# Moving the K up-projection of the second block's attention to another PSUM bank, with the waits that share that bank

A Trainium2 kernel in raw Bass, reviewed for correctness before it was run.

## The reference

~~~python
import numpy as np
import jax
import jax.numpy as jnp
def _softmax(x, axis=-1):
    return jax.nn.softmax(x, axis=axis)
def _gelu(x):
    return jax.nn.gelu(x, approximate=True)
def _silu(x):
    return jax.nn.silu(x)
def _sigmoid(x):
    return jax.nn.sigmoid(x)
def _layernorm(x, axis=-1, eps=1e-05):
    m = jnp.mean(x, axis=axis, keepdims=True)
    v = jnp.var(x, axis=axis, keepdims=True)
    return (x - m) / jnp.sqrt(v + eps)
def _scatter_add(tgt, idx, src, axis=0):
    return tgt.at[idx].add(src)
def _segment_sum(src, seg, n):
    return jax.ops.segment_sum(src, seg, n)
kernel_name = 'mk_prb_d2_jaxref_r8_78e25d'
def setup_inputs(seed: int=0):
    np.random.seed(seed)
    _w = jnp.asarray
    def _L0_attn_setup():
        import jax, jax.numpy as jnp
        import numpy as np
        D = 256
        key = jax.random.key(seed)
        ks = jax.random.split(key, 5)
        scale = 1.0 / np.sqrt(D)
        x = jax.random.normal(ks[0], (4, 512, D), dtype=jnp.float32)
        Wq = jax.random.normal(ks[1], (D, D), dtype=jnp.float32) * scale
        Wk = jax.random.normal(ks[2], (D, D), dtype=jnp.float32) * scale
        Wv = jax.random.normal(ks[3], (D, D), dtype=jnp.float32) * scale
        Wo = jax.random.normal(ks[4], (D, D), dtype=jnp.float32) * scale
        return {'x': x, 'Wq': Wq, 'Wk': Wk, 'Wv': Wv, 'Wo': Wo}
    _L0_attn_in = _L0_attn_setup()
    def _L0_ffn_setup():
        import jax, jax.numpy as jnp
        import numpy as np
        HIDDEN = 256
        N_EXPERTS = 8
        N_SHARED = 2
        TOP_K = 2
        MOE_FF = 176
        SHARED_FF = N_SHARED * MOE_FF
        SCALE = 2.5
        BATCH, SEQ = (2, 128)
        key = jax.random.key(seed)
        ks = jax.random.split(key, 8)
        s = 0.02
        return {'hidden_states': jax.random.normal(ks[0], (BATCH, SEQ, HIDDEN), jnp.float32), 'gate_w': jax.random.normal(ks[1], (N_EXPERTS, HIDDEN), jnp.float32) * s, 'shared_wg': jax.random.normal(ks[2], (SHARED_FF, HIDDEN), jnp.float32) * s, 'shared_wu': jax.random.normal(ks[3], (SHARED_FF, HIDDEN), jnp.float32) * s, 'shared_wd': jax.random.normal(ks[4], (HIDDEN, SHARED_FF), jnp.float32) * s, 'exp_wg': jax.random.normal(ks[5], (N_EXPERTS, MOE_FF, HIDDEN), jnp.float32) * s, 'exp_wu': jax.random.normal(ks[6], (N_EXPERTS, MOE_FF, HIDDEN), jnp.float32) * s, 'exp_wd': jax.random.normal(ks[7], (N_EXPERTS, HIDDEN, MOE_FF), jnp.float32) * s}
    _L0_ffn_in = _L0_ffn_setup()
    def _L1_attn_setup():
        import jax, jax.numpy as jnp
        import numpy as np
        D_MODEL = 256
        N_HEADS = 16
        D_HEAD = D_MODEL // N_HEADS
        D_Q = D_MODEL // 3
        D_KV = D_MODEL // 2
        D_QK_N = D_HEAD // 2
        D_QK_R = D_HEAD // 2
        EPS = 1e-05
        def _layernorm(x, g, b):
            mu = jnp.mean(x, axis=-1, keepdims=True)
            var = jnp.var(x, axis=-1, keepdims=True)
            return (x - mu) * jax.lax.rsqrt(var + EPS) * g + b
        def _rotary(x):
            d = x.shape[-1]
            inv_freq = (1.0 / 10000.0) ** (jnp.arange(0, d, 2, dtype=jnp.float32) / d)
            t = jnp.arange(x.shape[1], dtype=jnp.float32)
            freqs = t[:, None] * inv_freq[None, :]
            cos = jnp.cos(freqs)[None, :, None, :]
            sin = jnp.sin(freqs)[None, :, None, :]
            x1, x2 = jnp.split(x, 2, axis=3)
            return jnp.concatenate([x1 * cos + x2 * sin, -x1 * sin + x2 * cos], axis=3)
        key = jax.random.key(seed)
        ks = jax.random.split(key, 16)
        s = 0.02
        inp = {'x': jax.random.normal(ks[0], (2, 256, D_MODEL), dtype=jnp.float32), 'W_d_q': jax.random.normal(ks[1], (D_Q, D_MODEL), dtype=jnp.float32) * s, 'b_d_q': jnp.zeros((D_Q,), jnp.float32), 'q_norm_g': jnp.ones((D_Q,), jnp.float32), 'q_norm_b': jnp.zeros((D_Q,), jnp.float32), 'W_u_q': jax.random.normal(ks[2], (D_MODEL, D_Q), dtype=jnp.float32) * s, 'b_u_q': jnp.zeros((D_MODEL,), jnp.float32), 'W_d_kv': jax.random.normal(ks[3], (D_KV + D_QK_R, D_MODEL), dtype=jnp.float32) * s, 'b_d_kv': jnp.zeros((D_KV + D_QK_R,), jnp.float32), 'kv_norm_g': jnp.ones((D_KV,), jnp.float32), 'kv_norm_b': jnp.zeros((D_KV,), jnp.float32), 'W_u_kv': jax.random.normal(ks[4], (D_MODEL + N_HEADS * D_QK_N, D_KV), dtype=jnp.float32) * s, 'b_u_kv': jnp.zeros((D_MODEL + N_HEADS * D_QK_N,), jnp.float32), 'W_o': jax.random.normal(ks[5], (D_MODEL, D_MODEL), dtype=jnp.float32) * s, 'b_o': jnp.zeros((D_MODEL,), jnp.float32)}
        return inp
    _L1_attn_in = _L1_attn_setup()
    def _L1_ffn_setup():
        import jax, jax.numpy as jnp
        import numpy as np
        BLOCK_SIZE = 32
        HIDDEN_SIZE = 256
        MLP_DIM = 2048
        NVFP4_LUT = jnp.array([0.0, 0.5, 1.0, 1.5, 2.0, 3.0, 4.0, 6.0, 0.0, -0.5, -1.0, -1.5, -2.0, -3.0, -4.0, -6.0], dtype=jnp.float32)
        def dequant_nvfp4(W_packed, scales, block=BLOCK_SIZE):
            N = W_packed.shape[0]
            low = W_packed & 15
            high = W_packed >> 4 & 15
            idx = jnp.stack([low, high], axis=-1).reshape(N, -1)
            vals = NVFP4_LUT[idx]
            K = vals.shape[1]
            vals = vals.reshape(N, K // block, block) * scales[:, :, None]
            return vals.reshape(N, K)
        key = jax.random.key(seed)
        ks = jax.random.split(key, 7)
        x = jax.random.normal(ks[0], (4, 32, HIDDEN_SIZE), dtype=jnp.float32)
        gate_W_packed = jax.random.randint(ks[1], (MLP_DIM, HIDDEN_SIZE // 2), 0, 32, dtype=jnp.int32)
        gate_scales = jax.random.uniform(ks[2], (MLP_DIM, HIDDEN_SIZE // BLOCK_SIZE), dtype=jnp.float32) * 0.1 + 0.001
        up_W_packed = jax.random.randint(ks[3], (MLP_DIM, HIDDEN_SIZE // 2), 0, 32, dtype=jnp.int32)
        up_scales = jax.random.uniform(ks[4], (MLP_DIM, HIDDEN_SIZE // BLOCK_SIZE), dtype=jnp.float32) * 0.1 + 0.001
        down_W_packed = jax.random.randint(ks[5], (HIDDEN_SIZE, MLP_DIM // 2), 0, 32, dtype=jnp.int32)
        down_scales = jax.random.uniform(ks[6], (HIDDEN_SIZE, MLP_DIM // BLOCK_SIZE), dtype=jnp.float32) * 0.1 + 0.001
        return {'x': x, 'gate_W_packed': gate_W_packed, 'gate_scales': gate_scales, 'up_W_packed': up_W_packed, 'up_scales': up_scales, 'down_W_packed': down_W_packed, 'down_scales': down_scales}
    _L1_ffn_in = _L1_ffn_setup()
    _d = {'L0_attn_x': _L0_attn_in['x'], 'L0_attn_Wq': _L0_attn_in['Wq'], 'L0_attn_Wk': _L0_attn_in['Wk'], 'L0_attn_Wv': _L0_attn_in['Wv'], 'L0_attn_Wo': _L0_attn_in['Wo'], 'L0_ffn_gate_w': _L0_ffn_in['gate_w'], 'L0_ffn_shared_wg': _L0_ffn_in['shared_wg'], 'L0_ffn_shared_wu': _L0_ffn_in['shared_wu'], 'L0_ffn_shared_wd': _L0_ffn_in['shared_wd'], 'L0_ffn_exp_wg': _L0_ffn_in['exp_wg'], 'L0_ffn_exp_wu': _L0_ffn_in['exp_wu'], 'L0_ffn_exp_wd': _L0_ffn_in['exp_wd'], 'L1_attn_W_d_q': _L1_attn_in['W_d_q'], 'L1_attn_b_d_q': _L1_attn_in['b_d_q'], 'L1_attn_q_norm_g': _L1_attn_in['q_norm_g'], 'L1_attn_q_norm_b': _L1_attn_in['q_norm_b'], 'L1_attn_W_u_q': _L1_attn_in['W_u_q'], 'L1_attn_b_u_q': _L1_attn_in['b_u_q'], 'L1_attn_W_d_kv': _L1_attn_in['W_d_kv'], 'L1_attn_b_d_kv': _L1_attn_in['b_d_kv'], 'L1_attn_kv_norm_g': _L1_attn_in['kv_norm_g'], 'L1_attn_kv_norm_b': _L1_attn_in['kv_norm_b'], 'L1_attn_W_u_kv': _L1_attn_in['W_u_kv'], 'L1_attn_b_u_kv': _L1_attn_in['b_u_kv'], 'L1_attn_W_o': _L1_attn_in['W_o'], 'L1_attn_b_o': _L1_attn_in['b_o'], 'L1_ffn_gate_W_packed': _L1_ffn_in['gate_W_packed'], 'L1_ffn_gate_scales': _L1_ffn_in['gate_scales'], 'L1_ffn_up_W_packed': _L1_ffn_in['up_W_packed'], 'L1_ffn_up_scales': _L1_ffn_in['up_scales'], 'L1_ffn_down_W_packed': _L1_ffn_in['down_W_packed'], 'L1_ffn_down_scales': _L1_ffn_in['down_scales']}
    _x0 = _d['L0_attn_x']
    _d['L0_attn_x'] = jax.random.normal(jax.random.fold_in(jax.random.key(seed), 1), (8, 256, 256), dtype=_x0.dtype)
    del _x0
    return _d
def reference(L0_attn_x, L0_attn_Wq, L0_attn_Wk, L0_attn_Wv, L0_attn_Wo, L0_ffn_gate_w, L0_ffn_shared_wg, L0_ffn_shared_wu, L0_ffn_shared_wd, L0_ffn_exp_wg, L0_ffn_exp_wu, L0_ffn_exp_wd, L1_attn_W_d_q, L1_attn_b_d_q, L1_attn_q_norm_g, L1_attn_q_norm_b, L1_attn_W_u_q, L1_attn_b_u_q, L1_attn_W_d_kv, L1_attn_b_d_kv, L1_attn_kv_norm_g, L1_attn_kv_norm_b, L1_attn_W_u_kv, L1_attn_b_u_kv, L1_attn_W_o, L1_attn_b_o, L1_ffn_gate_W_packed, L1_ffn_gate_scales, L1_ffn_up_W_packed, L1_ffn_up_scales, L1_ffn_down_W_packed, L1_ffn_down_scales):
    def _L0_attn_ref(x, Wq, Wk, Wv, Wo):
        import jax, jax.numpy as jnp
        import numpy as np
        D = 256
        q = jnp.einsum('bsd,ed->bse', x, Wq)
        k = jnp.einsum('bsd,ed->bse', x, Wk)
        v = jnp.einsum('bsd,ed->bse', x, Wv)
        seq = x.shape[-2]
        denom = jnp.sqrt(jnp.float32(x.shape[-1])) / seq
        kvt = jnp.cumsum(k * v, axis=-2) * denom
        vhat = q * kvt
        return jnp.einsum('bse,fe->bsf', vhat, Wo)
    def _L0_ffn_ref(hidden_states, gate_w, shared_wg, shared_wu, shared_wd, exp_wg, exp_wu, exp_wd):
        import jax, jax.numpy as jnp
        import numpy as np
        HIDDEN = 256
        N_EXPERTS = 8
        N_SHARED = 2
        TOP_K = 2
        MOE_FF = 176
        SHARED_FF = N_SHARED * MOE_FF
        SCALE = 2.5
        BATCH, SEQ = (2, 128)
        B, S, D = hidden_states.shape
        T = B * S
        xf = hidden_states.reshape(T, D)
        scores = jax.nn.sigmoid(xf @ gate_w.T)
        topk_w, topk_idx = jax.lax.top_k(scores, TOP_K)
        topk_w = topk_w / (topk_w.sum(axis=-1, keepdims=True) + 1e-20)
        topk_w = topk_w * SCALE
        shared_out = jax.nn.silu(xf @ shared_wg.T) * (xf @ shared_wu.T) @ shared_wd.T
        h = jax.nn.silu(jnp.einsum('td,efd->etf', xf, exp_wg)) * jnp.einsum('td,efd->etf', xf, exp_wu)
        all_out = jnp.einsum('etf,edf->etd', h, exp_wd)
        picked = all_out[topk_idx, jnp.arange(T)[:, None]]
        routed_out = (topk_w[..., None] * picked).sum(axis=1)
        return (shared_out + routed_out).reshape(B, S, D)
    def _L1_attn_ref(x, W_d_q, b_d_q, q_norm_g, q_norm_b, W_u_q, b_u_q, W_d_kv, b_d_kv, kv_norm_g, kv_norm_b, W_u_kv, b_u_kv, W_o, b_o):
        import jax, jax.numpy as jnp
        import numpy as np
        D_MODEL = 256
        N_HEADS = 16
        D_HEAD = D_MODEL // N_HEADS
        D_Q = D_MODEL // 3
        D_KV = D_MODEL // 2
        D_QK_N = D_HEAD // 2
        D_QK_R = D_HEAD // 2
        EPS = 1e-05
        def _layernorm(x, g, b):
            mu = jnp.mean(x, axis=-1, keepdims=True)
            var = jnp.var(x, axis=-1, keepdims=True)
            return (x - mu) * jax.lax.rsqrt(var + EPS) * g + b
        def _rotary(x):
            d = x.shape[-1]
            inv_freq = (1.0 / 10000.0) ** (jnp.arange(0, d, 2, dtype=jnp.float32) / d)
            t = jnp.arange(x.shape[1], dtype=jnp.float32)
            freqs = t[:, None] * inv_freq[None, :]
            cos = jnp.cos(freqs)[None, :, None, :]
            sin = jnp.sin(freqs)[None, :, None, :]
            x1, x2 = jnp.split(x, 2, axis=3)
            return jnp.concatenate([x1 * cos + x2 * sin, -x1 * sin + x2 * cos], axis=3)
        B, T, C = x.shape
        H, dh, dqn, dqr, dkv = (N_HEADS, D_HEAD, D_QK_N, D_QK_R, D_KV)
        c_q = _layernorm(x @ W_d_q.T + b_d_q, q_norm_g, q_norm_b)
        q = (c_q @ W_u_q.T + b_u_q).reshape(B, T, H, dh).transpose(0, 2, 1, 3)
        q_n, q_r = (q[..., :dqn], q[..., dqn:])
        q_r = _rotary(q_r)
        c_kv = x @ W_d_kv.T + b_d_kv
        kv_n = _layernorm(c_kv[..., :dkv], kv_norm_g, kv_norm_b)
        k_r = c_kv[..., dkv:]
        kv = (kv_n @ W_u_kv.T + b_u_kv).reshape(B, T, H, dh + dqn).transpose(0, 2, 1, 3)
        k_n, v = (kv[..., :dqn], kv[..., dqn:])
        k_r = k_r.reshape(B, T, 1, dqr).transpose(0, 2, 1, 3)
        k_r = _rotary(k_r)
        k_r = jnp.broadcast_to(k_r, (B, H, T, dqr))
        q_full = jnp.concatenate([q_n, q_r], axis=-1)
        k_full = jnp.concatenate([k_n, k_r], axis=-1)
        scale = 1.0 / np.sqrt(dh)
        scores = jnp.einsum('bhqd,bhkd->bhqk', q_full, k_full) * scale
        causal = jnp.tril(jnp.ones((T, T), dtype=bool))
        scores = jnp.where(causal[None, None], scores, -jnp.inf)
        probs = jax.nn.softmax(scores, axis=-1)
        y = jnp.einsum('bhqk,bhkd->bhqd', probs, v)
        y = y.transpose(0, 2, 1, 3).reshape(B, T, C)
        return y @ W_o.T + b_o
    def _L1_ffn_ref(x, gate_W_packed, gate_scales, up_W_packed, up_scales, down_W_packed, down_scales):
        import jax, jax.numpy as jnp
        import numpy as np
        BLOCK_SIZE = 32
        HIDDEN_SIZE = 256
        MLP_DIM = 2048
        NVFP4_LUT = jnp.array([0.0, 0.5, 1.0, 1.5, 2.0, 3.0, 4.0, 6.0, 0.0, -0.5, -1.0, -1.5, -2.0, -3.0, -4.0, -6.0], dtype=jnp.float32)
        def dequant_nvfp4(W_packed, scales, block=BLOCK_SIZE):
            N = W_packed.shape[0]
            low = W_packed & 15
            high = W_packed >> 4 & 15
            idx = jnp.stack([low, high], axis=-1).reshape(N, -1)
            vals = NVFP4_LUT[idx]
            K = vals.shape[1]
            vals = vals.reshape(N, K // block, block) * scales[:, :, None]
            return vals.reshape(N, K)
        B, S, H = x.shape
        xt = x.reshape(B * S, H)
        Wg = dequant_nvfp4(gate_W_packed, gate_scales)
        Wu = dequant_nvfp4(up_W_packed, up_scales)
        Wd = dequant_nvfp4(down_W_packed, down_scales)
        gate = jnp.einsum('th,nh->tn', xt, Wg)
        up = jnp.einsum('th,nh->tn', xt, Wu)
        gelu = jnp.tanh(0.7978845608028654 * (gate + 0.044715 * gate ** 3)) * gate * 0.5 + gate * 0.5
        inter = gelu * up
        out = jnp.einsum('tn,hn->th', inter, Wd)
        return out.reshape(B, S, H)
    x = L0_attn_x
    xn = _layernorm(x, axis=-1)
    x = x + _L0_attn_ref(xn, L0_attn_Wq, L0_attn_Wk, L0_attn_Wv, L0_attn_Wo) + _L0_ffn_ref(xn, L0_ffn_gate_w, L0_ffn_shared_wg, L0_ffn_shared_wu, L0_ffn_shared_wd, L0_ffn_exp_wg, L0_ffn_exp_wu, L0_ffn_exp_wd)
    xn = _layernorm(x, axis=-1)
    x = x + _L1_attn_ref(xn, L1_attn_W_d_q, L1_attn_b_d_q, L1_attn_q_norm_g, L1_attn_q_norm_b, L1_attn_W_u_q, L1_attn_b_u_q, L1_attn_W_d_kv, L1_attn_b_d_kv, L1_attn_kv_norm_g, L1_attn_kv_norm_b, L1_attn_W_u_kv, L1_attn_b_u_kv, L1_attn_W_o, L1_attn_b_o) + _L1_ffn_ref(xn, L1_ffn_gate_W_packed, L1_ffn_gate_scales, L1_ffn_up_W_packed, L1_ffn_up_scales, L1_ffn_down_W_packed, L1_ffn_down_scales)
    return x
_drawn_inputs = setup_inputs
def setup_inputs(seed=0):
    import zlib
    import numpy as np
    out = dict(_drawn_inputs(seed))
    spreads = {'L1_attn_b_d_q': (0.0, 0.8),
     'L1_attn_q_norm_g': (1.0, 0.6),
     'L1_attn_q_norm_b': (0.0, 0.8),
     'L1_attn_b_u_q': (0.0, 0.8),
     'L1_attn_b_d_kv': (0.0, 0.8),
     'L1_attn_kv_norm_g': (1.0, 0.6),
     'L1_attn_kv_norm_b': (0.0, 0.8),
     'L1_attn_b_u_kv': (0.0, 0.8),
     'L1_attn_b_o': (0.0, 0.8)}
    factors = {'L1_attn_W_d_q': 8.0,
     'L1_attn_W_u_q': 8.0,
     'L1_attn_W_d_kv': 8.0,
     'L1_attn_W_u_kv': 8.0,
     'L1_attn_W_o': 8.0}
    for name, (base, spread) in spreads.items():
        noise = np.random.default_rng([zlib.crc32(name.encode()), seed]).standard_normal(out[name].shape)
        drawn = base * np.exp(spread * noise) if base else spread * noise
        out[name] = jnp.asarray(drawn.astype(out[name].dtype))
    for name, factor in factors.items():
        out[name] = (out[name] * factor).astype(out[name].dtype)
    return out
~~~

## The kernel before

This version passed the check below.

Parts that the change does not touch are left out, as marked.

~~~python
from contextlib import ExitStack
import concourse.bass as bass
from concourse import mybir
F32 = mybir.dt.float32
F32R = mybir.dt.float32r
BF16 = mybir.dt.bfloat16
F16 = mybir.dt.float16
I32 = mybir.dt.int32
U16 = mybir.dt.uint16
U32 = mybir.dt.uint32
ALU = mybir.AluOpType
ACT = mybir.ActivationFunctionType
AX = mybir.AxisListType
P = 128
D = 256
KD = D // P
BATCHES, SEQ = 8, 256
TOKENS = BATCHES * SEQ
NT = 512
G = TOKENS // NT
EPS = 1e-5
E_FF, N_EXP, SH_FF = 176, 8, 352
T0 = 3
ST_M = [128, 128, SH_FF - 256]
SU_W = SH_FF + N_EXP
HALVES, HG = 2, 2
TT = HG * NT // P
TILES = 23
PAIRS = (TILES + 1) // 2
LOWEST = [0] * 8 + [1] * 8 + [2] * 2 + [3, 4, 5, 6, 7]
ROWS = TILES * P
E_CH = E_FF // 2
E_COLS = 2 * 2 * E_FF + 2 * D
ROUTE_SCALE = 2.5
DENOM = float(D) ** 0.5 / SEQ
MLP = 2048
T1 = MLP // P
H, DH, DN, DR = 16, 16, 8, 8
D_Q, D_KV = D // 3, D // 2
C_W = D_Q + D_KV + DR
SCALE = float(DH) ** -0.5
SLOT = 6 * DH
MASKED = -1e30
Q_SLOTS = ((0, 1, 4), (2, 3), (5,))
K_SLOTS = ((0, 2, 5), (1, 3), (4,))
FILLS = (0, 1, 4, 5, 6, 7, 2, 3, 8, 9, 10, 11)
D_QR = D_Q + DR
C_BK, C_BQ, C_COS, C_SIN = 4, 6, 10, 12
COLS = 14
O_QKV = 3 * KD * D
O_O = 0
O_SG = O_O + KD * D
O_SU = O_SG + KD * SH_FF
O_SD = O_SU + KD * SU_W
O_E = O_SD + T0 * D
W0_COLS = O_E + N_EXP * E_COLS
PIECES0 = [(0, 896), (896, O_SD), (O_SD, O_E)] + [(O_E + e * E_COLS, O_E + (e + 1) * E_COLS) for e in range(N_EXP)]
R_MASK = P
R_DESC = R_MASK + N_EXP * TT
R_START = R_DESC + N_EXP
R_COLS = R_START + 24
ROUTE_STEPS = 31
ROUND = float(2 ** 23 + P - 1)
W4_BLOCK = 6 * 512
W4_LOADS = ((8, 12, 18), (12, 18, 21), (18, 24, 23))
A_DN = 0
A_UQ = A_DN + KD * 256
A_UKV = A_UQ + D
A_O = A_UKV + 2 * D
WA_COLS = A_O + KD * D
NS = 4
STAGE = E_COLS
EARLY, TURN_W = 13, 15
WARM = 5
FLIGHT = 4
QW = 512
NQ = 3 * MLP // QW
# ... lines 78 to 80 left out
IN_PLACE = 4
NP = 6
NE = 4
def transformer_blocks(nc, xT, xtok, w0, wa, turn_w, biasc, biasv, cols, spread_c, bo, ones_c, ident_c, identb_c,
                       mask_c, ones_rows, route_c, qs4, x1s, w4s, xs0, xs1, ys0, ys1, out):
    ctx = ExitStack()
    with ctx:
        def sb(name, shape, dt, where=ctx):
            return where.enter_context(nc.sbuf_tensor(name, shape, dt))
        def sem(name):
            return ctx.enter_context(nc.semaphore(name))
# ... lines 92 to 193 left out
        qp = sb("qp", [P, 3, KD, SEQ], BF16, c1)
        kp = sb("kp", [P, 3, KD, SEQ], BF16, c1)
        ph = sb("ph", [P, NP, NT], F16)
        pl = sb("pl", [P, NP, NT], F16)
        flat = lambda t: t[:, :, :].rearrange("p a b -> p (a b)")
        kf = xc[:, 0, :].rearrange("p (m t) -> p m t", m=KD)
        vf = xc[:, 1, :].rearrange("p (t h d) -> p t h d", t=2, h=H)
        qf = flat(sq)[:, 0:KD * SEQ].rearrange("p (m t) -> p m t", m=KD)
# ... lines 202 to 205 left out
        acc = ctx.enter_context(nc.psum_tensor("acc", [P, KD, NT], F32))
        ring = [ctx.enter_context(nc.psum_tensor(f"ring{i}", [P, NT], F32)) for i in range(4)]
        pm = ctx.enter_context(nc.psum_tensor("pm", [P, NT], F32))
        pv = ctx.enter_context(nc.psum_tensor("pv", [P, NT], F32))
# ... lines 210 to 253 left out
        s_qkv, s_vb, s_turnw, s_spread = map(sem, ("qkv", "v_biased", "rotary_in_weights", "spread_ready"))
        s_q0, s_qr, s_q1, s_q2 = map(sem, ("q_first", "q_rest", "q_second", "q_third"))
        s_k0, s_kr, s_k1, s_k2 = map(sem, ("k_first", "k_rest", "k_second", "k_third"))
        s_slot = [sem(f"slots_in{i}") for i in range(2)]
        s_s, s_mx, s_nm, s_mtr, s_mT = map(sem, ("score_bank", "score_max", "max_split", "max_turned", "max_in"))
        s_pha, s_phd = sem("probs_hi_by_act"), sem("probs_hi_by_dve")
        s_plp, s_pld = sem("probs_lo_by_pool"), sem("probs_lo_by_dve")
# ... lines 261 to 265 left out
        SLOTS = 16 * 12
# ... lines 267 to 316 left out
        def pair_tiles(pp):
            first = 2 * (pp % PAIRS)
            return min(2, TILES - first)
        xs_d, ys_d = (xs0, xs1), (ys0, ys1)
        rows_late = late[:, 4 * D:8 * D].rearrange("p (b d) -> p b d", d=D)
# ... lines 322 to 344 left out
        TURNED = len(pieces) - 1
# ... lines 346 to 370 left out
        STORES = NQ - IN_PLACE
# ... lines 372 to 379 left out
        def _(sp):
# ... lines 381 to 509 left out
            def place(nb):
                for m in range(KD):
# ... lines 512 to 515 left out
                    def k_slots(part):
                        for i in K_SLOTS[part]:
                            sp.dma_start(kT[i * DH:(i + 1) * DH, rows, :], kp[:, part, m, :]).then_inc(s_slot[m], 16)
                    if nb:
                        sp.wait_ge(s_sT, 12 * nb - 6 + 6 * m)
# ... lines 521 to 530 left out
                    sp.wait_ge(s_k2, nb + 1)
                    k_slots(2)
            for n in range(G, 2 * G + 1):
                if n > G:
                    sp.wait_ge(s_res, n)
                    sp.dma_start(out[:, :, (n - 1 - G) * NT:(n - G) * NT], xg(n - 1)).then_inc(s_out, 16)
                    sp.wait_ge(s_out, 16 * n)
                    if n + 1 < 2 * G:
                        x_in(n + 1)
                if n < 2 * G:
                    place(2 * (n - G))
                    if n == G:
                        w4_load(2)
                    place(2 * (n - G) + 1)
        @block.tensor
        def _(pe):
            def prod(o, lo_hi_w, x_hi, x_lo, first, last):
                w_hi, w_lo = lo_hi_w
                pe.matmul(o, w_hi, x_hi, start=first, stop=False, skip_group_check=True)
                pe.matmul(o, w_lo, x_hi, start=False, stop=False, skip_group_check=True)
                return pe.matmul(o, w_hi, x_lo, start=False, stop=last, skip_group_check=True)
            def ln_mean(n):
                m = n - G
                pe.wait_ge(s_cadd, 4 * (m + 1))
                if n > G:
                    pe.wait_ge(s_act, T0 * G + (m - 1) * T1 + 10)
                for k in range(KD):
                    mm = pe.matmul(ln_bank(n), ones[:, :], xg(n)[:, k, :], start=k == 0, stop=k == KD - 1)
                mm.then_inc(s_mean, 1)
            def ln_var(n):
                pe.wait_ge(s_sq, n - G + 1)
                for i in range(4):
                    for k in range(KD):
                        mm = pe.matmul(ln_bank(n)[:, i:i + 1], sq[:, k, i * P:(i + 1) * P], ones[:, 0:1],
                                       start=i == 0 and k == 0, stop=k == KD - 1, skip_group_check=True)
                mm.then_inc(s_var, 1)
            def ln_wide(n):
                pe.wait_ge(s_rstd, n - G + 1)
                for i in range(4):
                    mm = pe.matmul(ln_bank(n)[:, i * P:(i + 1) * P], lnc[:, 1, i:i + 1].to_broadcast([P, P]), identf[:, :],
                                   start=i == 0, stop=True, skip_group_check=True)
                mm.then_inc(s_wide, 1)
            def normed(n):
                pe.wait_ge(s_xl, n - G + 1)
                pe.wait_ge(s_xh, n - G + 1)
            def back(c):
                pe.wait_ge(s_cw, c + 1)
                if c == 0:
                    pe.wait_ge(s_rt, ROUTE_STEPS * HALVES)
                else:
                    pe.wait_ge(s_cadd, c // 2 * 2)
                for k in range(KD):
                    mm = pe.transpose(back_bank(c)[:, k * P:(k + 1) * P], back_rows(c)[:, 1, k * P:(k + 1) * P], identf[:, :])
                mm.then_inc(s_cbt, 1)
            def down(tile_no, col, rows, last, first=False):
                pe.wait_ge(s_hl, tile_no + 1)
                th, tl = h_parts(tile_no)
                for m in range(KD):
                    s = slice(col + m * P, col + (m + 1) * P)
                    mm = prod(acc[:, m, :], (wh[0:rows, s], wl[0:rows, s]), th[0:rows, :], tl[0:rows, :],
                              first, last)
                mm.then_inc(s_dn, 1)
            def turn_tokens(g):
                pe.wait_ge(s_xnn, 4 * (g + 1))
                if g == 1:
                    pe.wait_ge(s_xl0, KD)
                elif g:
                    pe.wait_ge(s_res, g - 1)
                for k in range(KD):
                    for i in range(4):
                        mm = pe.transpose(acc[:, k, i * P:(i + 1) * P], tokens(g, i)[:, k * P:(k + 1) * P], identf[:, :])
                    mm.then_inc(s_xt, 1)
            def turn_logits(h):
                pe.wait_ge(s_lgt, HG * (h + 1))
                if h:
                    pe.wait_ge(s_rt, ROUTE_STEPS)
                for i in range(TT):
                    mm = pe.transpose(logit_bank(h)[:, i * N_EXP:(i + 1) * N_EXP],
                                      logit_part(i // 4)[:, i % 4 * P:(i % 4 + 1) * P],
                                      identf[ST_M[2]:ST_M[2] + N_EXP, ST_M[2]:ST_M[2] + N_EXP])
                mm.then_inc(s_lg, 1)
            def counts(h):
                pe.wait_ge(s_rt, ROUTE_STEPS * h + 12)
                if h == 0:
                    pe.wait_ge(s_const, 32)
                n = N_EXP * TT
                pe.matmul(count_bank(h)[:, 0:n], rc[:, 0:P], rs[:, 0, :], start=True, stop=True, skip_group_check=True)
                pe.matmul(count_bank(h)[:, n:2 * n], ones[:, :], rs[:, 0, :], start=True, stop=True,
                          skip_group_check=True).then_inc(s_pfx, 1)
            def qkv(g, m, j):
                which, bank, done = ((2, (0, 3), s_v), (1, (1, 0), s_k), (0, (2, 1), s_q))[j]
                if g and m == 0 and j != 1:
                    pe.wait_ge(s_h, T0 * g - (j == 0))
                if m == 1 and j == 1:
                    pe.wait_ge(s_vs, 2 * g + 1)
                if m == 1 and j == 2:
                    pe.wait_ge(s_kv, 2 * g + 1)
                xi, xo = x_parts(g)
                for k in range(KD):
                    if m == 0 and j == 0:
                        pe.wait_ge(s_xl0, KD * g + k + 1)
                    s = w0k(which * KD * D, D, k, m * P, (m + 1) * P)
                    mm = prod(ring[bank[m]][:, :], (wqh[:, s], wql[:, s]), xi[:, k, :], xo[:, k, :], k == 0, k == KD - 1)
# ... lines 634 to 666 left out
            def attn_out(g):
                pe.wait_ge(s_vhl, 2 * g + 2)
                pe.wait_ge(s_xl0, KD * min(g + 2, G))
                for m in range(KD):
                    for k in range(KD):
# ... lines 672 to 782 left out
                    turn_rows(0)
                shared_down(g, 2)
            at = [None] * HALVES * TILES
            pe.wait_ge(s_rt, ROUTE_STEPS)
            at[0] = expert_at(0)
            for q in range(HALVES * TILES):
                expert_in(q, at[q])
                if q == HALVES * TILES - 1:
                    for i in range(2):
                        pe.wait_ge(s_wlo[i], len(lo_of[i]))
                    normed(G)
                    latents(0)
                if q + 1 < HALVES * TILES:
                    if q + 1 == TILES:
                        pe.wait_ge(s_rt, ROUTE_STEPS * HALVES)
                    at[q + 1] = expert_at(q + 1)
                if turned_in(q) is not None:
                    turn_rows(turned_in(q))
                if q >= 1:
                    turn_gated(q - 1)
                if q == TILES + 11:
                    back(0)
                    back(1)
                if q == TILES + 13:
                    back(2)
                    back(3)
                if q == TILES + 14:
                    ln_mean(G)
                if q == TILES + 17:
                    ln_var(G)
                if q == TILES + 19:
                    ln_wide(G)
                if q >= 2:
                    expert_out(q - 2, at[q - 2])
            turn_gated(HALVES * TILES - 1)
            for q in (HALVES * TILES - 2, HALVES * TILES - 1):
                expert_out(q, at[q])
            def turn_latents(nb):
                pe.wait_ge(s_cn, 4 * (nb + 1))
                for t in range(2):
                    pe.transpose(ring[2][0:D_QR, t * P:(t + 1) * P], cn[:, t, 0:D_QR], identf[:, :])
                    mm = pe.transpose(ring[2][:, SEQ + t * P:SEQ + (t + 1) * P], cn[:, t, D_QR:], identf[:, :])
                mm.then_inc(s_ctr, 1)
            def up_q(nb):
                pe.wait_ge(s_ctl, 2 * nb + 2)
                for m in range(KD):
                    s = slice(A_UQ + m * P, A_UQ + (m + 1) * P)
                    mm = prod(ring[2][:, m * SEQ:(m + 1) * SEQ], (ah[0:D_Q, s], al[0:D_Q, s]), cth[0:D_Q, 0, :],
                              ctl[0:D_Q, 0, :], True, True)
                mm.then_inc(s_qkv, 1)
            def up_k(nb):
                pe.wait_ge(s_qr, 2 * nb + 2)
                if nb == 0:
                    pe.wait_ge(s_spread, 1)
                for m in range(KD):
                    s = slice(A_UKV + m * P, A_UKV + (m + 1) * P)
                    o = ring[2][:, m * SEQ:(m + 1) * SEQ]
                    for part in (cth, ctl):
                        pe.matmul(o, spread[0:D_QR, :], part[0:D_QR, 0, :], start=part is cth, stop=False,
                                  skip_group_check=True)
                    mm = prod(o, (ah[:, s], al[:, s]), cth[:, 1, :], ctl[:, 1, :], False, True)
                mm.then_inc(s_qkv, 1)
            def up_v(nb):
                pe.wait_ge(s_kr, 2 * nb + 2)
                off = A_UKV + D
                for t in range(2):
                    th, tl = cth[:, 1, t * P:(t + 1) * P], ctl[:, 1, t * P:(t + 1) * P]
                    o = ring[2][:, t * D:(t + 1) * D]
                    pe.matmul(o, th, ah[:, off:off + D], start=True, stop=False, skip_group_check=True)
                    pe.matmul(o, tl, ah[:, off:off + D], start=False, stop=False, skip_group_check=True)
                    mm = pe.matmul(o, th, al[:, off:off + D], start=False, stop=True, skip_group_check=True)
                mm.then_inc(s_qkv, 1)
            def scores(nb, *fills):
                for j in fills:
                    if j % 6 == 0:
                        pe.wait_ge(s_slot[j // 6], SLOTS * (nb + 1))
                    if j == 0:
                        if nb == 0:
                            pe.wait_ge(s_const, 16 * 9)
                            pe.wait_ge(s_prep, SETUP0 + SETUP1)
                        else:
                            pe.wait_ge(s_e, 12 * nb)
                    if j >= 2:
                        pe.wait_ge(s_mx, 12 * nb + j - 1)
                    f = FILLS[j]
                    i = 0 if f < 4 else 1
                    width = (i + 1) * P
                    heads = range(4 * f, 4 * f + 4) if i == 0 else range(2 * (f - 4), 2 * (f - 4) + 2)
                    for n, h in enumerate(heads):
                        o = ring[j % 2][:, n * width:(n + 1) * width]
                        pe.matmul(o, qT[0:SLOT, h, i * P:(i + 1) * P], kT[0:SLOT, h, 0:width], start=n == 0, stop=False,
                                  skip_group_check=True)
                    on_diagonal(ring[j % 2], len(heads), i * P, maskq).then_inc(s_s, 1)
            def on_diagonal(bank, heads, at, mask):
                blocks = bank[:, :].rearrange("p (n w) -> p n w", n=heads)[:, :, at:at + P]
                return pe.matmul(blocks, ident[:, :], mask[:, :].unsqueeze(1).to_broadcast([P, heads, P]), start=False,
                                 stop=True, skip_group_check=True)
            def turn_max(nb):
                pe.wait_ge(s_nm, 2 * nb + 2)
                mbank = ring[3][:, :].bitcast(BF16)
                for i in range(2):
                    mm = pe.transpose(mbank[0:2 * H, i * P:(i + 1) * P],
                                      nm[:, i, :, :].rearrange("p a h -> p (a h)"), ident[:, :])
                mm.then_inc(s_mtr, 1)
            def probs(nb, *fills):
                for f in fills:
                    if f == 0:
                        pe.wait_ge(s_ones, 16)
                        pe.wait_ge(s_md, 32 * (nb + 1))
                        pe.wait_ge(s_mx, 12 * nb + 12)
                    if f >= 2:
                        pe.wait_ge(s_e, 12 * nb + f - 1)
                    hg, part = f // 3, f % 3
                    kt = 0 if part < 2 else 1
                    heads = range(4 * hg + 2 * part, 4 * hg + 2 * part + 2) if kt == 0 else \
                        range(4 * hg, 4 * hg + 4)
                    width = SEQ - kt * P
                    for n, h in enumerate(heads):
                        o = ring[f % 2][:, n * width:(n + 1) * width]
                        pe.matmul(o, kT[0:SLOT + 2, h, kt * P:(kt + 1) * P], qT[0:SLOT + 2, h, kt * P:SEQ], start=n == 0,
                                  stop=False, skip_group_check=True)
                    on_diagonal(ring[f % 2], len(heads), 0, maskk).then_inc(s_sT, 1)
            def values(nb, hg):
                n = 4 * nb + hg
                pe.wait_ge(s_pha, 2 * n + 2)
                pe.wait_ge(s_phd, n + 1)
                pe.wait_ge(s_plp, 2 * n + 2)
                pe.wait_ge(s_pld, n + 1)
                if hg == 0:
                    pe.wait_ge(s_mT, nb + 1)
                    pe.wait_ge(s_vsp, 4 * (nb + 1))
                else:
                    pe.wait_ge(s_yst, 2 * n - 1)
                bank = ring[3]
                for i in range(2):
                    for hn in range(4):
                        o = bank[:, (4 * i + hn) * 51:(4 * i + hn + 1) * 51]
                        for kt in range(i + 1):
                            if kt == 0:
                                slot, col = (3 * n + hn // 2) % NP, (hn % 2) * SEQ + i * P
                            else:
                                slot, col = (3 * n + 2) % NP, hn * P
                            vv = v3[:, kt, 4 * hg + hn, :, :].rearrange("p s d -> p (s d)")
                            pe.matmul(o, ph[:, slot, col:col + P], vv, start=kt == 0, stop=False,
                                      skip_group_check=True)
                            mm = pe.matmul(o, pl[:, slot, col:col + P], vv, start=False, stop=kt == i,
                                           skip_group_check=True)
                mm.then_inc(s_y, 1)
            def turn_y(nb):
                pe.wait_ge(s_yn, 4 * nb + 4)
                for m in range(KD):
                    for i in range(2):
                        mm = pe.transpose(ring[3][:, m * SEQ + i * P:m * SEQ + (i + 1) * P],
                                          y[:, i, 8 * m:8 * m + 8, :].rearrange("p h d -> p (h d)"), identf[:, :])
                mm.then_inc(s_ytr, 1)
            def project(nb):
                g, hb = nb // 2, nb % 2
                pe.wait_ge(s_yl, nb + 1)
                for m in range(KD):
                    for k in range(KD):
                        s = w0k(A_O, D, k, m * P, (m + 1) * P)
                        mm = prod(acc[:, m, hb * SEQ:(hb + 1) * SEQ], (ah[:, s], al[:, s]), yh[:, k, :],
                                  yl[:, k, :], False, False)
                mm.then_inc(s_ao, 1)
            def half1(g, t, half):
                bank = pv if half else ring[2] if second_gate(t) else pm
                for k in range(KD):
                    c = gate_up_at(t, half, k)
                    mm = prod(bank[:, :], (wh[:, c:c + P], wl[:, c:c + P]), xh[:, k, :], xl[:, k, :], k == 0,
                              k == KD - 1)
                return mm
            for g in range(G):
                b0, b1 = 2 * g, 2 * g + 1
                def gate1(t):
                    n = T0 * G + g * T1 + t
                    if g == 0 and t == 0:
                        pe.wait_ge(s_w4, 2 * (step_of(5) + 1))
                    elif g == 0 and t % 4 == 0:
                        pe.wait_ge(s_w4in[t // 4 - 1], 32)
                    if g == 0 and t == 4:
                        pe.wait_ge(s_w4, 4 * NQ)
                    if g == 0 and t == 0:
# ... lines 965 to 1096 left out
        def _(a):
# ... lines 1098 to 1243 left out
                    gated_hi(q - 1)
                if W4_AT.get(q, 1) % 2 == 0:
                    scales_hi(W4_AT[q] // 2)
                if q == 16:
                    a.wait_ge(s_disp[1], 16 * 2 * TT)
                    weights(13)
                if q == 18:
                    weights(14)
                if 9 <= q - TILES < 13:
                    weigh_first(q - TILES - 9)
                if q == TILES + 15:
                    ln_square(G)
                if q == TILES + 18:
                    ln_std(G)
                if q == TILES + 20:
                    ln_hi(G)
                if q >= 2 and pair_done(q - 2) is not None:
                    expert_rows(pair_done(q - 2))
            gated_hi(HALVES * TILES - 1)
            def latents_std(nb):
                a.wait_ge(s_bn, 8 * (nb + 1))
                a.activation(cstd[:, :], mv[:, :, 1], ACT.Sqrt, bias=epsb[:, :]).then_inc(s_cstd, 1)
            expert_rows(HALVES * PAIRS - 2)
            latents_std(0)
            expert_rows(HALVES * PAIRS - 1)
            def affine_latents(nb):
                if nb == 0:
                    a.wait_ge(s_const, 16 * 9)
                a.wait_ge(s_ctr, nb + 1)
                for w, rows in ((0, D_QR), (1, P)):
                    a.activation(ctf[0:rows, w, :], ring[2][0:rows, w * SEQ:(w + 1) * SEQ], ACT.Identity,
                                 scale=gb[0:rows, 2 * w:2 * w + 1], bias=gb[0:rows, 2 * w + 1:2 * w + 2]).then_inc(s_ct, 1)
                for w, rows in ((0, D_QR), (1, P)):
                    a.wait_ge(s_ct, 2 * nb + w + 1)
                    a.activation(cth[0:rows, w, :], ctf[0:rows, w, :], ACT.Copy).then_inc(s_cth, 1)
            def q_first(nb):
                a.wait_ge(s_qkv, 3 * nb + 1)
                if nb == 0:
                    a.wait_ge(s_turnw, 5)
                else:
                    for done in s_slot:
                        a.wait_ge(done, SLOTS * nb)
                for m in range(KD):
                    a.activation(qp[:, 0, m, :], ring[2][:, m * SEQ:(m + 1) * SEQ], ACT.Identity,
                                 bias=bqc[:, 0, m:m + 1]).then_inc(s_q0, 1)
            def q_second(nb):
                a.wait_ge(s_qr, 2 * nb + 2)
                a.activation(qp[:, 1, :, :], qf, ACT.Copy).then_inc(s_q1, 1)
            def k_first(nb):
                a.wait_ge(s_qkv, 3 * nb + 2)
                for m in range(KD):
                    a.activation(kp[:, 0, m, :], ring[2][:, m * SEQ:(m + 1) * SEQ], ACT.Identity,
                                 bias=gb[:, C_BK + m:C_BK + m + 1]).then_inc(s_k0, 1)
            def k_second(nb):
                a.wait_ge(s_kr, 2 * nb + 2)
                a.activation(kp[:, 1, :, :], kf, ACT.Copy).then_inc(s_k1, 1)
            def activate1(n):
                a.wait_ge(s_gate, n - T0 * G + 1)
                a.wait_ge(s_hl, n - 1)
                bank = ring[2] if second_gate((n - T0 * G) % T1) else pm
                a.activation(hf[:, n % 2, :], bank[:, :], ACT.Gelu_apprx_tanh).then_inc(s_act, 1)
            def place_max(nb):
                a.wait_ge(s_mtr, nb + 1)
                a.activation(mT[0:2 * H, :], ring[3][:, :].bitcast(BF16)[0:2 * H, 0:SEQ], ACT.Copy).then_inc(s_mT, 1)
                a.wait_ge(s_mT, nb + 1)
                for part in range(2):
                    a.dma_start(qT[SLOT + part:SLOT + part + 1, :, :], mT[part * H:(part + 1) * H, :]).then_inc(s_md, 16)
            def exponentials(nb, f):
                n = 12 * nb + f
                a.wait_ge(s_sT, n + 1)
                last = n - NE
                if last >= 0 and last % 3 == 2:
                    a.wait_ge(s_pld, last // 3 + 1)
                elif last >= 0:
                    a.wait_ge(s_plp, 2 * (last // 3) + last % 3 + 1)
                a.activation(exps(n), ring[f % 2][:, :], ACT.Exp, scale=SCALE).then_inc(s_e, 1)
                if n % 3 != 1:
                    a.wait_ge(s_e, n + 1)
                    if n >= NP:
                        a.wait_ge(s_y, (n - NP) // 3 + 1)
                    a.activation(ph[:, n % NP, :], exps(n), ACT.Copy).then_inc(s_pha, 1)
            def y_hi(nb):
                a.wait_ge(s_ytr, nb + 1)
                if nb >= 1:
                    a.wait_ge(s_ao, nb)
                a.activation(yh[:, :, :], ring[3][:, :].rearrange("p (k t) -> p k t", k=KD), ACT.Copy).then_inc(s_yh, 1)
            for g in range(G):
                b0, b1 = 2 * g, 2 * g + 1
                tile = lambda t: T0 * G + g * T1 + t
                gelu = lambda t: activate1(tile(t))
                hi = lambda t: split_h(tile(t), P)
                def probs_e(nb, *fills):
                    for f in fills:
                        exponentials(nb, f)
                if g == 0:
                    a.wait_ge(s_const, 16 * 9)
                    a.wait_ge(s_res, G)
                    a.wait_ge(s_w4, 4 * NQ)
                    a.activation(spread[:, :], spreadf[:, :], ACT.Copy).then_inc(s_spread, 1)
                gelu(0)
                hi(0)
                affine_latents(b0)
                gelu(1)
# ... lines 1347 to 1578 left out
        def _(v):
# ... lines 1580 to 1700 left out
            def owners(h):
# ... lines 1702 to 1707 left out
                v.wait_ge(s_rt, r + 30)
                v.tensor_scalar(w_at[0:1, h, :], rt[0:1, 3, 0:24], float(N_EXP - 1), float(E_COLS), ALU.min,
                                ALU.mult).then_inc(s_rt, 1)
            def attention(g, m):
# ... lines 1712 to 1899 left out
                if q == TILES + 13:
                    add_rows(2)
                    add_rows(3)
                if q == TILES + 15:
                    ln_centre(G)
                if q == TILES + 18:
                    ln_inverse(G)
                if q == TILES + 19:
                    ln_scale(G)
            latent_stats(0)
            gated_lo(HALVES * TILES - 1)
            latent_spread(0)
            v.wait_ge(s_res, G)
            def gated1(n):
                v.wait_ge(s_act, n + 1)
                v.wait_ge(s_gu, n + 1)
                v.tensor_tensor(hf[:, n % 2, :], hf[:, n % 2, :], pv[:, :], ALU.mult).then_inc(s_h, 1)
            def norm_latents(nb):
                v.wait_ge(s_cstd, nb + 1)
                v.wait_ge(s_bn, 8 * nb + 8)
                v.reciprocal(crs[:, :], cstd[:, :]).then_inc(s_crs, 1)
                v.wait_ge(s_crs, nb + 1)
                for t in range(2):
                    for w in range(2):
                        i = 2 * t + w
                        v.tensor_scalar(cn[:, t, seg[w]], c[:, t, seg[w]], mv[:, i, 0:1], crs[:, i:i + 1],
                                        ALU.subtract, ALU.mult).then_inc(s_cn, 1)
            def latents_lo(nb):
                for w, rows in ((0, D_QR), (1, P)):
                    v.wait_ge(s_cth, 2 * nb + w + 1)
                    sub(ctl[0:rows, w, :], ctf[0:rows, w, :], cth[0:rows, w, :]).then_inc(s_ctl, 1)
            tiles = lambda bank: bank[:, :].rearrange("p (t n) -> p t n", t=2)
            both = lambda ap: ap.unsqueeze(1).to_broadcast([P, 2, ap.shape[1]])
            def turn_bias():
                v.wait_ge(s_const, 16 * 9)
                v.tensor_tensor(bqc[:, :, :], gb[:, C_BQ:C_BQ + 4].rearrange("p (i m) -> p i m", i=2),
                                gb[:, C_COS:C_COS + 4].rearrange("p (i m) -> p i m", i=2), ALU.mult).then_inc(s_turnw, 1)
                v.wait_ge(s_turnw, 4)
                v.tensor_tensor(bqc[:, 0, :], bqc[:, 0, :], bqc[:, 1, :], ALU.add).then_inc(s_turnw, 1)
            def q_rest(nb):
                v.wait_ge(s_q0, 2 * nb + 2)
                for m in range(KD):
                    v.scalar_tensor_tensor(out=qf[:, m, :], in0=ring[2][:, m * SEQ:(m + 1) * SEQ],
                                           scalar=bqc[:, 0, m:m + 1], in1=qp[:, 0, m, :], op0=ALU.add,
                                           op1=ALU.subtract).then_inc(s_qr, 1)
            def q_third(nb):
                v.wait_ge(s_q1, nb + 1)
                v.tensor_tensor(qp[:, 2, :, :], qf, qp[:, 1, :, :], ALU.subtract).then_inc(s_q2, 1)
            def k_rest(nb):
                v.wait_ge(s_k0, 2 * nb + 2)
                for m in range(KD):
                    v.scalar_tensor_tensor(out=kf[:, m, :], in0=ring[2][:, m * SEQ:(m + 1) * SEQ],
                                           scalar=gb[:, C_BK + m:C_BK + m + 1], in1=kp[:, 0, m, :], op0=ALU.add,
                                           op1=ALU.subtract).then_inc(s_kr, 1)
            def k_third(nb):
                v.wait_ge(s_k1, nb + 1)
                v.tensor_tensor(kp[:, 2, :, :], kf, kp[:, 1, :, :], ALU.subtract).then_inc(s_k2, 1)
            def bias_v(nb):
                v.wait_ge(s_qkv, 3 * nb + 3)
                if nb:
                    v.wait_ge(s_vsp, 4 * nb)
                v.tensor_tensor(vf.rearrange("p t h d -> p t (h d)"), tiles(ring[2]), both(bv[:, :]),
                                ALU.add).then_inc(s_vb, 1)
            def maxima(nb, *fills):
                for j in fills:
                    v.wait_ge(s_s, 12 * nb + j + 1)
                    f = FILLS[j]
                    i = 0 if f < 4 else 1
                    nh = 4 if i == 0 else 2
                    h0 = 4 * f if i == 0 else 2 * (f - 4)
                    v.tensor_reduce(mx[:, i, h0:h0 + nh], ring[j % 2][:, :].rearrange("p (n k) -> p n k", n=nh),
                                    AX.X, ALU.max).then_inc(s_mx, 1)
            def split_max(nb):
                v.wait_ge(s_mx, 12 * (nb + 1))
                v.tensor_scalar(nm[:, :, 0, :], mx[:, :, :], -1.0, None, ALU.mult).then_inc(s_nm, 1)
                v.wait_ge(s_nm, 2 * nb + 1)
                v.scalar_tensor_tensor(out=nm[:, :, 1, :], in0=mx[:, :, :], scalar=-1.0, in1=nm[:, :, 0, :],
                                       op0=ALU.mult, op1=ALU.subtract).then_inc(s_nm, 1)
            def normalize(nb, hg):
                n = 4 * nb + hg
                v.wait_ge(s_y, n + 1)
                if n >= 1:
                    v.wait_ge(s_yn, n)
                bank = ring[3][:, 0:8 * 51].rearrange("p (x s d) -> p x d s", x=8, s=3)
                v.tensor_reduce(ys[:, :, :], bank, AX.X, ALU.add).then_inc(s_yst, 1)
                v.wait_ge(s_yst, 2 * n + 1)
                v.reciprocal(yr[:, :], ys[:, :, DH]).then_inc(s_yst, 1)
                v.wait_ge(s_yst, 2 * n + 2)
                v.tensor_tensor(y[:, :, 4 * hg:4 * hg + 4, :],
                                ys[:, :, 0:DH].rearrange("p (i h) d -> p i h d", i=2),
                                yr[:, :].rearrange("p (i h) -> p i h", i=2).unsqueeze(3).to_broadcast([P, 2, 4, DH]),
                                ALU.mult).then_inc(s_yn, 1)
            def probs_hi(nb, hg):
                n = 12 * nb + 3 * hg + 1
                v.wait_ge(s_e, n + 1)
                if n >= NP:
                    v.wait_ge(s_y, (n - NP) // 3 + 1)
                v.tensor_copy(ph[:, n % NP, :], exps(n)).then_inc(s_phd, 1)
            def probs_lo(nb, hg):
                n = 12 * nb + 3 * hg + 2
                v.wait_ge(s_pha, 2 * (n // 3) + 2)
                v.tensor_tensor(pl[:, n % NP, :], exps(n), ph[:, n % NP, :], ALU.subtract).then_inc(s_pld, 1)
            def y_lo(nb):
# ... lines 2003 to 2203 left out
def kernel(**inputs):
# ... lines 2205 to 2209 left out
    for name, a in _layouts(inputs).items():
        a = np.ascontiguousarray(a)
        arrays[name] = a
        args[name] = nc.dram_tensor(name, a.shape, mybir.dt.from_np(a.dtype), kind="ExternalInput").ap()
    args["out"] = nc.dram_tensor("out", (P, KD, TOKENS), F32, kind="ExternalOutput").ap()
    args["x1s"] = nc.dram_tensor("x1s", (P, KD, TOKENS), F32, kind="Internal").ap()
    for name in ("xs0", "xs1", "ys0", "ys1"):
        args[name] = nc.dram_tensor(name, (ROWS, D), F32, kind="Internal").ap()
    args["w4s"] = nc.dram_tensor("w4s", (P, 2 * NQ, 2, QW), F32, kind="Internal").ap()
# ... lines 2219 to 2223 left out
~~~

## The change

The Q, K and V up-projections of each batch shared `ring[2]`, so each had to wait until the one before it had been read out. The change puts K in `ring[3]`, so that `up_k` can run right behind `up_q` while Q is still being evacuated, and `up_v` then waits only for the Q reads. New waits on `s_kr` and `s_mT` fit K's turn in `ring[3]` between three of its other users: the row transposes of `back`, the turned maxima, and the value products.

~~~diff
--- before.py
+++ after.py
@@ -578,8 +578,10 @@
                 if c == 0:
                     pe.wait_ge(s_rt, ROUTE_STEPS * HALVES)
                 else:
                     pe.wait_ge(s_cadd, c // 2 * 2)
+                if c >= 4 and c % 4 == 0:
+                    pe.wait_ge(s_kr, 4 * (c // 4) - 2)
                 for k in range(KD):
                     mm = pe.transpose(back_bank(c)[:, k * P:(k + 1) * P], back_rows(c)[:, 1, k * P:(k + 1) * P], identf[:, :])
                 mm.then_inc(s_cbt, 1)
             def down(tile_no, col, rows, last, first=False):
@@ -830,21 +832,22 @@
                     mm = prod(ring[2][:, m * SEQ:(m + 1) * SEQ], (ah[0:D_Q, s], al[0:D_Q, s]), cth[0:D_Q, 0, :],
                               ctl[0:D_Q, 0, :], True, True)
                 mm.then_inc(s_qkv, 1)
             def up_k(nb):
-                pe.wait_ge(s_qr, 2 * nb + 2)
+                if nb % 2:
+                    pe.wait_ge(s_mT, nb)
                 if nb == 0:
                     pe.wait_ge(s_spread, 1)
                 for m in range(KD):
                     s = slice(A_UKV + m * P, A_UKV + (m + 1) * P)
-                    o = ring[2][:, m * SEQ:(m + 1) * SEQ]
+                    o = ring[3][:, m * SEQ:(m + 1) * SEQ]
                     for part in (cth, ctl):
                         pe.matmul(o, spread[0:D_QR, :], part[0:D_QR, 0, :], start=part is cth, stop=False,
                                   skip_group_check=True)
                     mm = prod(o, (ah[:, s], al[:, s]), cth[:, 1, :], ctl[:, 1, :], False, True)
                 mm.then_inc(s_qkv, 1)
             def up_v(nb):
-                pe.wait_ge(s_kr, 2 * nb + 2)
+                pe.wait_ge(s_qr, 2 * nb + 2)
                 off = A_UKV + D
                 for t in range(2):
                     th, tl = cth[:, 1, t * P:(t + 1) * P], ctl[:, 1, t * P:(t + 1) * P]
                     o = ring[2][:, t * D:(t + 1) * D]
@@ -878,8 +881,10 @@
                 return pe.matmul(blocks, ident[:, :], mask[:, :].unsqueeze(1).to_broadcast([P, heads, P]), start=False,
                                  stop=True, skip_group_check=True)
             def turn_max(nb):
                 pe.wait_ge(s_nm, 2 * nb + 2)
+                if nb % 2 == 0:
+                    pe.wait_ge(s_kr, 2 * nb + 2)
                 mbank = ring[3][:, :].bitcast(BF16)
                 for i in range(2):
                     mm = pe.transpose(mbank[0:2 * H, i * P:(i + 1) * P],
                                       nm[:, i, :, :].rearrange("p a h -> p (a h)"), ident[:, :])
@@ -909,8 +914,9 @@
                 pe.wait_ge(s_plp, 2 * n + 2)
                 pe.wait_ge(s_pld, n + 1)
                 if hg == 0:
                     pe.wait_ge(s_mT, nb + 1)
+                    pe.wait_ge(s_kr, 2 * min(nb + 2, 2 * G))
                     pe.wait_ge(s_vsp, 4 * (nb + 1))
                 else:
                     pe.wait_ge(s_yst, 2 * n - 1)
                 bank = ring[3]
@@ -1291,9 +1297,9 @@
                 a.activation(qp[:, 1, :, :], qf, ACT.Copy).then_inc(s_q1, 1)
             def k_first(nb):
                 a.wait_ge(s_qkv, 3 * nb + 2)
                 for m in range(KD):
-                    a.activation(kp[:, 0, m, :], ring[2][:, m * SEQ:(m + 1) * SEQ], ACT.Identity,
+                    a.activation(kp[:, 0, m, :], ring[3][:, m * SEQ:(m + 1) * SEQ], ACT.Identity,
                                  bias=gb[:, C_BK + m:C_BK + m + 1]).then_inc(s_k0, 1)
             def k_second(nb):
                 a.wait_ge(s_kr, 2 * nb + 2)
                 a.activation(kp[:, 1, :, :], kf, ACT.Copy).then_inc(s_k1, 1)
@@ -1947,9 +1953,9 @@
                 v.tensor_tensor(qp[:, 2, :, :], qf, qp[:, 1, :, :], ALU.subtract).then_inc(s_q2, 1)
             def k_rest(nb):
                 v.wait_ge(s_k0, 2 * nb + 2)
                 for m in range(KD):
-                    v.scalar_tensor_tensor(out=kf[:, m, :], in0=ring[2][:, m * SEQ:(m + 1) * SEQ],
+                    v.scalar_tensor_tensor(out=kf[:, m, :], in0=ring[3][:, m * SEQ:(m + 1) * SEQ],
                                            scalar=gb[:, C_BK + m:C_BK + m + 1], in1=kp[:, 0, m, :], op0=ALU.add,
                                            op1=ALU.subtract).then_inc(s_kr, 1)
             def k_third(nb):
                 v.wait_ge(s_k1, nb + 1)
~~~

## The check

The check is the build for the chip, then a run in the instruction-level simulator with its race detector on. The run must end, and the outputs must be finite and agree with the reference within bounds. The ways it can end:

A. it passes
B. a data race: two accesses to the same memory (SBUF, PSUM or DRAM) that nothing orders, a PSUM bank conflict among them
C. a semaphore race: a wait that different increments can meet, or an increment or clear that is not ordered with a wait and can change what the wait sees
D. deadlock or hang: instructions wait on each other for ever, whether the build finds the cycle, the simulator stops, or the run times out
E. NaN or inf turns up in an output or on the way
F. wrong values: finite, but they differ from the reference by more than the check allows
G. a read of memory that was never written or still holds another tile's data, or an access out of bounds
H. the build refuses the kernel: no space, an operand or instruction that the hardware rules do not allow, or a check of the builder such as low-precision accumulation
I. the chip stops the program with an error

## The review, before the run

The PE, ACT and DVE schedules inside `for g in range(G)` are partly left out, so the order of calls is inferred from the visible waits.

**`ring[2]` after the move.**
- `up_v` writes it after `pe.wait_ge(s_qr, 2 * nb + 2)`. `q_rest` is the last Q reader and itself waits for both `q_first` increments. Safe.
- `s_qkv` still counts Q, K, V in PE order, so 3nb+1, +2 and +3 keep their meaning.

**`ring[3]`, K readers.**
- `k_first` waits for `s_qkv` 3nb+2, and `k_rest` waits for `s_k0` 2nb+2. The two readers do not overlap on the bank.
- All three places that name the bank of K's PSUM output name `ring[3]`; offsets and widths are unchanged. Each `up_k` half still starts with `start=part is cth` over its own columns and closes before the other opens, so no live partial sum is cleared.

**`ring[3]`, write after read.**
- `up_k(0)` follows `up_q(0)`, which waits on `s_ctl`. That chain passes through ACT after its last `expert_rows`. Safe.
- `up_k(odd)` waits `s_mT >= nb`, so `place_max(nb-1)` has read the turned maxima. This implies the PE order `turn_max(b0)`, `up_k(b1)`, `values(b0, 0)`.
- `up_k(even)` for nb >= 2 adds no wait. That is sound if it comes after `project(nb-1)`, which waits on `s_yl` and so on the last y read of `ring[3]`.
- `turn_max(even)` and `back(4, 8, 12)` wait for `k_rest` of the group's first batch: 2, 6, 10, and 14 for `turn_max(6)`. These match `up_k(b0)` sitting at the head of iteration g.
- `back(5..7)` and the DVE reads of those rows against `up_k(b1)` depend on hidden order. Some race risk remains.

**The wait in `values`.** This deserves the least trust: `pe.wait_ge(s_kr, 2 * min(nb + 2, 2 * G))`. `k_rest` gives two increments per batch, so the target 2(nb+2) means that `k_rest(nb+1)` has finished.

| nb | target | needs `k_rest` of |
|---|---|---|
| 0 | 4 | batch 1, same group |
| 1 | 6 | batch 2, next group |
| 2 | 8 | batch 3, same group |
| 3 | 10 | batch 4, next group |
| 7 | 16 | batch 7, clamped |

For even nb this is the right guard. For nb = 1 only 4 increments exist once group 0's K is done. The other two come from `k_rest(2)`, which needs `k_first(2)`, which needs `up_k(2)` on the PE. The clamp repairs only nb = 7.

Could `up_k(2)` be issued before `values(1, 0)`?
- It needs `affine_latents(2)`. ACT runs `affine_latents(b0)` at the top of iteration g = 1, after `gelu(0)` of that group.
- `exponentials(1, 6)` is n = 18. It waits `s_y >= (18 - 6) // 3 + 1 = 5`, which is `values(1, 0)` itself. If batch 1's exponentials belong to iteration 0, ACT cannot reach `affine_latents(2)` until `values(1, 0)` has run.
- Both loop bodies name only `b0, b1 = 2 * g, 2 * g + 1`; no carried-over batch is visible.
- `half1` reads the single `xh`/`xl` pair, so the next group's latents should come only after all 16 gate/up tiles of group 0. `project(1)` still has to add into group 0's `acc`.
- The parity tests in `up_k` and `turn_max` also fit a schedule that finishes both batches inside one iteration.

On that order the PE stops at `values(1, 0)` with `s_kr` at 4 and a target of 6. `up_k(2)` sits behind it in the same queue. ACT then stalls on `s_y`, DVE on later products, and SP on `s_res`. A target of `2 * (nb // 2 * 2 + 2)` would ask only for K of the same group.

**Numerics and layout.** Arithmetic, dtypes and shapes are unchanged. No new read of unwritten memory is visible.

Chances: A 15%, B 9%, C 2%, D 70%, E 1%, F 1%, G 1%, H 1%, I 0%.

Forecast: D

## The result

The version deadlocked.

~~~text
DeadlockException: Deadlock detected!
simulate(): machine quiescent with 13 timeline(s) still parked — deadlock:
  core 0 I-10126: parked on SemWait { wait: SyncWait { sync_type: semaphore, id: 231, ant_name: Some("probs_hi_by_act"), wait_mode: sem_ge_imm, wait_value: Some(13), wait_reg: None }, receive_overhead_ns: 35 }
  core 0 I-10128: parked on DeviceAcquire { device: Engine { engine: Pool, component: WAIT_STAGE }, role: OTHER, parts: DeviceParts { mask: 65535, mode: 0 } }
  core 0 I-10130: parked on DeviceAcquire { device: Engine { engine: Pool, component: WAIT_STAGE }, role: OTHER, parts: DeviceParts { mask: 65535, mode: 0 } }
  core 0 I-10132: parked on DeviceAcquire { device: Engine { engine: Pool, component: WAIT_STAGE }, role: OTHER, parts: DeviceParts { mask: 65535, mode: 0 } }
  core 0 I-10134: parked on DeviceAcquire { device: Engine { engine: Pool, component: WAIT_STAGE }, role: OTHER, parts: DeviceParts { mask: 65535, mode: 0 } }
  core 0 I-10136: parked on DeviceAcquire { device: Engine { engine: Pool, component: WAIT_STAGE }, role: OTHER, parts: DeviceParts { mask: 65535, mode: 0 } }
  core 0 I-10138: parked on DeviceAcquire { device: Engine { engine: Pool, component: WAIT_STAGE }, role: OTHER, parts: DeviceParts { mask: 65535, mode: 0 } }
  core 0 I-10141: parked on DeviceAcquire { device: Engine { engine: Pool, component: WAIT_STAGE }, role: OTHER, parts: DeviceParts { mask: 65535, mode: 0 } }
  core 0 I-11556: parked on SemWait { wait: SyncWait { sync_type: semaphore, id: 239, ant_name: Some("y_bank"), wait_mode: sem_ge_imm, wait_value: Some(5), wait_reg: None }, receive_overhead_ns: 11 }
  core 0 I-382: parked on SemWait { wait: SyncWait { sync_type: semaphore, id: 187, ant_name: Some("residual"), wait_mode: sem_ge_imm, wait_value: Some(5), wait_reg: None }, receive_overhead_ns: 0 }
  core 0 I-4848: parked on SemWait { wait: SyncWait { sync_type: semaphore, id: 221, ant_name: Some("k_rest"), wait_mode: sem_ge_imm, wait_value: Some(6), wait_reg: None }, receive_overhead_ns: 12 }
  core 0 I-8819: parked on SemWait { wait: SyncWait { sync_type: semaphore, id: 239, ant_name: Some("y_bank"), wait_mode: sem_ge_imm, wait_value: Some(5), wait_reg: None }, receive_overhead_ns: 8 }
  core 0 I-8821: parked on DeviceAcquire { device: Engine { engine: Activation, component: WAIT_STAGE }, role: OTHER, parts: DeviceParts { mask: 65535, mode: 0 } }
  Core 0: DVE waits for PE, PE waits for DVE.
[cut]
~~~

## The repair

A later version passed the same check. Against the failing version:

~~~diff
--- before.py
+++ after.py
@@ -909,19 +909,19 @@
                     on_diagonal(ring[f % 2], len(heads), 0, maskk).then_inc(s_sT, 1)
             def values(nb, hg):
                 n = 4 * nb + hg
                 pe.wait_ge(s_pha, 2 * n + 2)
                 pe.wait_ge(s_phd, n + 1)
                 pe.wait_ge(s_plp, 2 * n + 2)
                 pe.wait_ge(s_pld, n + 1)
                 if hg == 0:
                     pe.wait_ge(s_mT, nb + 1)
-                    pe.wait_ge(s_kr, 2 * min(nb + 2, 2 * G))
+                    pe.wait_ge(s_kr, 2 * (nb + 2 - nb % 2))
                     pe.wait_ge(s_vsp, 4 * (nb + 1))
                 else:
                     pe.wait_ge(s_yst, 2 * n - 1)
                 bank = ring[3]
                 for i in range(2):
                     for hn in range(4):
                         o = bank[:, (4 * i + hn) * 51:(4 * i + hn + 1) * 51]
                         for kt in range(i + 1):
                             if kt == 0:
~~~

## Why

The fault is the wait added in `values`:

`pe.wait_ge(s_kr, 2 * min(nb + 2, 2 * G))`

`k_rest` increments `s_kr` once for each `m` in `range(KD)`, so twice a batch. The target 2(nb+2) therefore asks that `k_rest(nb + 1)` is over. For nb = 0 it is 4, which is K of the same group's second batch. For nb = 1 it is 6, which is K of batch 2, in the next group.

The message fits `values(1, 0)`, counted as follows.

- **ACT.** `probs_hi_by_act` is short of 13. ACT adds one for every fill with `n % 3 != 1`. Fills 0 to 17 give 12, so the missing copy is n = 18, which is `exponentials(1, 6)`. Its wait is `(18 - 6) // 3 + 1` = 5 on `s_y`, one of the two `y_bank` waits for 5. Fill 17 needed `s_y` >= 4, so `values(0, 3)` had run and `values(1, 0)` had not.
- **DVE.** In the printed DVE code two waits ask for 5 on `s_y`: `normalize(1, 0)` and `probs_hi(1, 2)`. The latter first needs `s_e` >= 20, which ACT, held at fill 18, cannot give. That leaves `normalize(1, 0)`.
- **PE.** It is parked on `k_rest` >= 6. `turn_max(2)` and `back(8)` could also ask for 6, but the repair changes only the line in `values` and the run passes.

The cycle needs two queues. On PE, the `s_kr` wait stands before the products of `values(1, 0)`, and those products give the fifth `s_y`. On DVE, `normalize(1, 0)` stands before the end of `k_rest(2)`: DVE is parked at the first while `s_kr` is still below 6. So PE waits for an increment behind `normalize(1, 0)`, and DVE waits for an increment behind PE's own wait. This is the tool's last line, "DVE waits for PE, PE waits for DVE."

The rest follows. ACT waits for the same `s_y`. Pool waits for ACT's thirteenth copy, with its later instructions queued behind. SP waits on `residual` >= 5, the first wait of its trip n = 5.

The repair changes one line, to `pe.wait_ge(s_kr, 2 * (nb + 2 - nb % 2))`. The targets become 4, 4, 8, 8, 12, 12, 16, 16. For even nb nothing changes, and PE still waits until the second batch's K has been read out of `ring[3]` before it overwrites the bank. For odd nb the target is the batch's own K. That count is met earlier: the scores of the batch need its K slots, which need `k_third`, `k_second` and so `k_rest`. The clamp is no longer needed, since nb = 6 and 7 both give 16.

This is a cure rather than a way to silence the check. For nb = 1 the wait asked for K that could not be ready (nb = 3 and 5 have the same form of target; nb = 7 is clamped to its own K), and the repaired version passed with the race detector on. If `up_k(2)` stood before `values(1, 0)` on PE, dropping the wait would have left unread K in `ring[3]` to be overwritten; the pass argues against that order.

The move to `ring[3]` and the added waits in `back`, `up_k` and `turn_max` are untouched by the repair and did not cause the deadlock.

Not settled: the exact place of `up_k(2)` on PE, because those loop bodies are left out. The cycle holds either way.

## On a chip

Yes, the kernel would hang on a chip (not run). The cycle is in the code's own waits: the Trainium skill's PSUM page calls the VectorE queue strict FIFO and has matmuls start and complete in program order, and "Debugging Trainium Hangs" names unsatisfiable semaphore waits as a usual cause of a hang, which ends in an execute timeout.

## The review in hindsight

The review was right. The deciding step was to put numbers into the new wait for odd nb: "1 | 6 | batch 2, next group", and then to notice that "The clamp repairs only nb = 7." It also picked out `exponentials(1, 6)`, n = 18, with `s_y` >= 5, which is where ACT parked. Its proposed target `2 * (nb // 2 * 2 + 2)` gives the same eight values as the repair.

The cycle can be closed by a shorter way than the review took. The review led through ACT, `affine_latents(2)` and `up_k(2)`, whose place had to be inferred, and left DVE at "DVE on later products". The shorter cycle runs through DVE: `normalize(1, 0)` needs the fifth `s_y`, and the unfinished `k_rest(2)` lies behind it in the same queue. That needs no guess about where `up_k(2)` stands on PE, only the order of `normalize(1, 0)` and `k_rest(2)` on DVE, which the message shows and the printed code leaves out.

The race risk it left open around `back` did not show itself: the repaired version keeps those lines and passed.

## What to carry to other kernels

When a change adds a wait whose target is computed from the trip number, write out the target for every trip and name the call that gives the last increment. For each, check that this call does not sit, on any engine, behind something that needs the waiting instruction's own result. If work is issued in pairs, try both parities: a bound that looks one batch ahead was right for even batches here and crossed into the next group for odd ones, while the clamp covered only the last.
